# A change to a kernel

A Trainium2 kernel in raw Bass. Each change is traced through the code before it is run; then its result is given, and at the end why.

## The inputs

From the reference program:

~~~python
kernel_name = 'mk_prb_d1_jaxref_r4_2d4126'
~~~

The reference program's inputs, by name, type and shape:

~~~text
L0_attn_x: float32 [8, 512, 256]
L0_attn_W_q: float32 [256, 256]
L0_attn_b_q: float32 [256]
L0_attn_W_k: float32 [256, 256]
L0_attn_b_k: float32 [256]
L0_attn_W_v: float32 [256, 256]
L0_attn_b_v: float32 [256]
L0_attn_W_o: float32 [256, 256]
L0_attn_b_o: float32 [256]
L0_attn_rel_k_table: float32 [5, 16]
L0_attn_rel_v_table: float32 [5, 16]
L0_ffn_W_r: float32 [256, 256]
L0_ffn_W_k: float32 [256, 256]
L0_ffn_W_v: float32 [256, 256]
L0_ffn_mu_r: float32 [256]
L0_ffn_mu_k: float32 [256]
~~~

## The kernel

This version passes the check below. Parts that the changes do not touch are left out, as marked.

~~~python
# ... lines 1 to 4 stand in the diff
F16 = mybir.dt.float16
F32R = mybir.dt.float32r
I32 = mybir.dt.int32
ALU = mybir.AluOpType
ACT = mybir.ActivationFunctionType
P = 128
HEADS, HD = 16, 16
CH = 2
GROUP = 4
STEPS = 8
SLOTS = 8
# ... lines 16 to 21 stand in the diff
ROOT_GUESS = 0x5F3759DF
NEWTON = 3
KEY_AT = [768, 0, 512, 384]
HEAD_COLS = 1280
# ... lines 26 to 33 left out
MAX_BANK = [n % 3 for n in range(STEPS * SLOTS - 1)] + [1]
JOBS = [
# ... lines 36 to 64 left out
BANK_OF = {(what, which): bank for what, which, _, _, bank, _ in JOBS}
class Batch:
# ... lines 67 to 73 left out
    def parity(self):
        return self.offset % 2
    def real(self, batches):
        return self.register is not None or 0 <= self.offset < batches
    def is_first(self, offset):
        return self.register is None and self.offset == offset
    def index(self):
        return self.offset if self.register is None else self.register * 2 + self.offset
class Count:
    def __init__(self, sem, n, first, unit=1):
        self.sem, self.n, self.first, self.unit = sem, n, first, unit
    def after(self, it, pos):
        fixed = (self.n * (it.offset - self.first[0]) + pos - self.first[1] + 1) * self.unit
        if it.register is None:
            return self.sem, max(fixed, 0)
        assert fixed > 0, "an event before the first, in the loop"
        return self.sem, it.register * (2 * self.n * self.unit) + fixed
    def happened(self, it, pos):
        return it.register is not None or (it.offset, pos) >= self.first
def rwkv_attention_block(nc, x, W_q, b_q, W_k, b_k, W_v, b_v, W_o, b_o, rel_k, rel_v, W_r, W_fk, W_fv,
                         mu_r, mu_k, out):
    BATCHES, SEQ, E = x.shape
    TB = SEQ // P
    NG = HEADS // GROUP
# ... lines 98 to 100 left out
    with ExitStack() as ctx:
# ... lines 102 to 105 left out
        w_v, w_o, w_rT, w_fvT = (sb(n, [P, CH, E]) for n in ("w_v", "w_o", "w_rT", "w_fvT"))
# ... lines 107 to 110 left out
        rel_v_all = sb("rel_v_all", [P, 3, HD])
        b_o_all = sb("b_o_all", [P, E])
        v_bias = sb("v_bias", [P, 3, E])
# ... lines 114 to 126 left out
        yT = turns[:, :].rearrange("p (c n) -> p c n", n=SEQ)
        xf = sb("xf", [P, CH, SEQ + 1])
        dx = sb("dx", [P, CH, SEQ])
        xr = sb("xr", [P, CH, SEQ])
        xk = dx
# ... lines 132 to 137 left out
        band = [sb(f"band{i}", [P, TB, 2, HEADS]) for i in range(2)]
        v0 = [sb(f"v0_{i}", [P, TB, HEADS, 2 * HD]) for i in range(2)]
        v_own = [sb(f"v_own{i}", [P, TB, E]) for i in range(2)]
        v_prev = [sb(f"v_prev{i}", [P, TB, E]) for i in range(2)]
        v_next = band_prod[:, 0, :, :].rearrange("p c n -> p (c n)").rearrange("p (t n) -> p t n", n=E)
        ffn_act = sb("ffn_act", [P, CH, SEQ])
        gate = sb("gate", [P, TB, E])
        q_stack = [sb(f"q_stack{g}", [P, GROUP, SEQ], F16) for g in range(NG)]
        k_stack = [sb(f"k_stack{g}", [P, GROUP, SEQ], F16) for g in range(NG)]
# ... lines 147 to 151 left out
        b_v_all = staging[:, 9 * E:10 * E]
# ... lines 153 to 169 left out
        bank = [ctx.enter_context(nc.psum_tensor(f"bank{i}", [P, 512], F32)) for i in range(8)]
        max_bank, fill_bank, o_bank, spare = bank[0:3], bank[3:5], bank[5], bank[6:8]
        weights_in = [sem(f"w_{n}_in") for n in ("q", "k", "v", "o", "ffn")]
        rows_in = sem("rows_in")
        consts_ready, vconsts_ready, turned_weights, cols_made = (
            sem(n) for n in ("consts_ready", "vconsts_ready", "turned_weights", "cols_made"))
        weights_taken, cols_taken, rows_ready, zeros_ready, w_halved = (
            sem(n) for n in ("weights_taken", "cols_taken", "rows_ready", "zeros_ready", "w_halved"))
        pool_waited, dve_waited, sp_waited = sem("pool_waited"), sem("dve_waited"), sem("sp_waited")
        def count(name, n, first, unit=1):
            return Count(sem(name), n, first, unit)
        x_loaded = count("x_loaded", 1, (-2, 0), 16)
# ... lines 182 to 194 left out
        split_stored = [count(f"split_stored{c}", 4, (-1, 0), 16) for c in range(CH)]
        stack_loaded = [count(f"stack_loaded{g}", 6, (0 if g == 3 else -1, 0), 16) for g in range(NG)]
        pairs_summed = count("pairs_summed", 1, (-1, 0))
        pairs_taken = count("pairs_taken", 1, (-1, 0))
# ... lines 199 to 205 stand in the diff
        x_high_made = count("x_high_made", 2, (-1, 0))
        xk_high_made = count("xk_high_made", 2, (-1, 0))
        x_rested = count("x_rested", 2, (-1, 0))
        xk_halved = count("xk_halved", 2, (-1, 0))
        xk_rested = count("xk_rested", 2, (-1, 0))
        mixed = count("mixed", 4, (-1, 0))
        ffn_k_made = count("ffn_k_made", 2, (-1, 0))
        relu_made = count("relu_made", 2, (-1, 0))
# ... lines 214 to 220 stand in the diff
        residual_copied = count("residual_copied", 2, (-1, 0))
        max_scored = count("max_scored", 64, (-1, 40))
        max_taken = count("max_taken", 64, (-1, 40))
        beside_made = count("beside_made", 3, (-1, 0))
# ... lines 225 to 229 left out
        m_row = [count(f"m_row{g}", 1, (-1 if g == 0 else 0, 0), 16) for g in range(NG)]
# ... lines 231 to 236 left out
        band_values = count("band_values", 4, (0, 1))
# ... lines 238 to 241 left out
        y_turned = count("y_turned", 2, (1, 0))
        yT_stored = count("yT_stored", 2, (1, 0))
        o_made = count("o_made", 2, (1, 0))
# ... lines 245 to 251 stand in the diff
                if n < 0:
                    n, at = n + len(JOBS), at - 1
                what, _, ahead, pos, b, _ = JOBS[n]
                if b == bank and (at.offset < -1 or (at + ahead).real(BATCHES)):
                    return last_read[what].after(at, pos)
# ... lines 257 to 265 left out
        def has_ln(it):
            return it.register is not None or it.offset <= 6
# ... lines 268 to 275 left out
        TAIL = {0: (-1, 2), 2: (-1, 3), 4: (0, 0), 6: (0, 1)}
        TAKE = (5, 21, 38, 51)
# ... lines 278 to 281 left out
        def _(sp):
            def load_weights():
                for n, (src, dst) in enumerate(((W_q, w_whole[0]), (W_k, w_whole[1]), (W_v, w_v), (W_o, w_o))):
                    sp.dma_start(dst[:, :, :], src.rearrange("(c p) n -> p c n", p=P)).then_inc(weights_in[n], 16)
# ... lines 286 to 288 left out
            def load_stack(it, g):
                c, half = g // 2, g % 2
# ... lines 291 to 293 left out
                sp.sem_inc(sp_waited, 1)
                if it.register is not None or it.offset >= 0:
                    sp.wait_ge(*scored.after(it, 10 * g + 9))
                both = "(h r) t -> r h t"
                sp.dma_start(q_stack[g][0:32, :, :], q_src.rearrange(both, r=32)).then_inc(stack_loaded[g].sem, 16)
                sp.dma_start(k_stack[g][0:32, :, :], k_src.rearrange(both, r=32)).then_inc(stack_loaded[g].sem, 16)
                sp.dma_start(k_stack[g][32:64, :, :], k_src.rearrange(both, r=32)).then_inc(stack_loaded[g].sem, 16)
                halves = q_src.rearrange("(h l e) t -> l e h t", l=2, e=HD)
                sp.dma_start(q_stack[g][32:48, :, :], halves[1]).then_inc(stack_loaded[g].sem, 16)
                sp.dma_start(q_stack[g][48:64, :, :], halves[0]).then_inc(stack_loaded[g].sem, 16)
                sp.dma_start(q_stack[g][64:65, :, :], q_stack[g][65:66, :, :]).then_inc(stack_loaded[g].sem, 16)
            def store_split(it, c):
                for n, (src, dst, half, ready) in enumerate((
                        (qh, split_q, 0, q_taken), (ql, split_q, 1, q_low),
                        (kh, split_k, 0, k_high), (kl, split_k, 1, k_low))):
                    if n == 0 and (it.register is not None or it.offset >= 0):
                        for g in (2 * c, 2 * c + 1):
                            sp.wait_ge(*stack_loaded[g].after(it if g == 3 else it - 1, 5))
                            sp.sem_inc(sp_waited, 1)
                    sp.wait_ge(*ready.after(it, c))
                    sp.dma_start(dst[c].rearrange("(h l e) t -> h l e t", l=2, e=HD)[:, half, :, :],
                                 src[:, c, :]).then_inc(split_stored[c].sem, 16)
            def body(it):
                nxt, late = it + 1, it - 1
                if it.real(BATCHES):
                    load_stack(late, 3)
                if has_ln(it):
                    if it.register is not None or it.offset > -2:
                        sp.wait_ge(*ln_step.after(late, 0))
                        sp.sem_inc(sp_waited, 1)
                    if it.register is not None or it.offset >= 0:
                        sp.wait_ge(*residual_copied.after(late, 1))
                    ahead = it + 2
                    where = ahead.offset if it.register is None else ahead.index() % BATCHES
                    sp.dma_start(x_nat[it.parity][:, :, :], x_rows[bass.ds(where, 1)].rearrange("o p t e -> p (o t) e")
                                 if it.register is not None else x_rows[where]).then_inc(x_loaded.sem, 16)
# ... lines 330 to 336 stand in the diff
                    store_split(it, 1)
                    load_stack(it, 1)
                if late.real(BATCHES):
                    for j in range(2):
                        sp.wait_ge(*summed.after(it, j))
                        at = late.index()
                        dst = (out_rows[bass.ds(at, 1)].rearrange("o p t e -> p (o t) e")
# ... lines 344 to 350 stand in the diff
                    sp.dma_start(prev[1:113, :, :], v_next[0:112, :, :]).then_inc(v_shifted.sem, 16)
                    sp.dma_start(prev[113:128, :, :], v_next[112:127, :, :]).then_inc(v_shifted.sem, 16)
                    sp.dma_start(prev[0:1, 1:TB, :], v_next[127:128, 0:TB - 1, :]).then_inc(v_shifted.sem, 16)
                    load_stack(it, 2)
            iterations(sp, body)
            for j in range(2):
                sp.wait_ge(*out_stored[j].after(Batch(BATCHES), 0))
        @block.gpsimd
        def _(pool):
# ... lines 360 to 365 left out
            nc.gpsimd.affine_select(out=head_ones[:, :], in_=head_ones[:, :], compare_op=ALU.is_ge, fill=0.0,
                                    base=0, pattern=[[-HD, 32]], channel_multiplier=1).then_inc(consts_ready, 1)
# ... lines 368 to 370 left out
            nc.gpsimd.affine_select(out=head_ones[:, :], in_=head_ones[:, :], compare_op=ALU.is_ge, fill=0.0,
                                    base=HD - 1, pattern=[[HD, 32]], channel_multiplier=-1).then_inc(consts_ready, 1)
# ... lines 373 to 376 left out
            for i in range(2):
                nc.gpsimd.memset(v_prev[i][0:1, 0, :], 0.0).then_inc(consts_ready, 1)
                nc.gpsimd.memset(v0[i][:, :, :, HD:2 * HD], 1.0).then_inc(consts_ready, 1)
# ... lines 380 to 386 stand in the diff
                nc.gpsimd.tensor_tensor(ql[:, c, :], qf[:, c, :], qh[:, c, :], ALU.subtract).then_inc(q_low.sem, 1)
            def split_k_low(it, c):
                pool.wait_ge(*k_high.after(it, c))
                pool.wait_ge(*split_stored[c].after(it - 1, 3))
                nc.gpsimd.tensor_tensor(kl[:, c, :], kf[:, c, :], kh[:, c, :], ALU.subtract).then_inc(k_low.sem, 1)
# ... lines 392 to 402 stand in the diff
                            nc.gpsimd.tensor_tensor(x_low[:, c, :], xf[:, c, 1:SEQ + 1], x_high[:, c, :].bitcast(F32),
                                                    ALU.subtract).then_inc(x_rested.sem, 1)
                        for c in range(CH):
                            pool.wait_ge(*xf_stored.after(it, c))
                            if c == 0:
                                pool.wait_ge(*ffn_k_made.after(it - 1, 1))
                            nc.gpsimd.tensor_tensor(dx[:, c, :], xf[:, c, 0:SEQ], xf[:, c, 1:SEQ + 1],
                                                    ALU.subtract).then_inc(dx_made.sem, 1)
                    if s == 1 and it.real(BATCHES):
# ... lines 412 to 422 stand in the diff
                        split_q_low(it, 1)
                    if it.real(BATCHES):
                        g, i0 = s // 2, 2 * (s % 2)
                        pr = probs[g % 2][:, i0:i0 + 2, :]
                        for j, f in ((0, 2), (1, 3), (3, 3), (2, 4)):
                            pool.wait_ge(*probs_made.after(it, 5 * s + f))
                            pool.sem_inc(pool_waited, 1)
                            width = P if j == TB - 1 else P + 1
                            part = pr[:, :, KEY_AT[j]:KEY_AT[j] + width]
                            nc.gpsimd.affine_select(out=part, in_=part, compare_op=ALU.is_ge, fill=0.0, base=-2,
                                                    pattern=[[0, 2], [1, width]],
# ... lines 434 to 439 stand in the diff
                            nc.gpsimd.tensor_tensor(x_low[:, c, :], xk[:, c, :], x_high[:, c, :].bitcast(F32),
                                                    ALU.subtract).then_inc(xk_rested.sem, 1)
                    if s in BAND and (it + BAND[s][0]).real(BATCHES):
                        at, g = it + BAND[s][0], BAND[s][1]
                        pos = g + 1
                        e_own = band_exp[g][:, 0].rearrange("p h t -> p t h")
                        e_prev = band_exp[g][:, 1].rearrange("p h t -> p t h")
                        hs = slice(GROUP * g * HD, GROUP * (g + 1) * HD)
                        own = v_own[at.parity][:, :, hs].rearrange("p t (h d) -> p t h d", d=HD)
# ... lines 449 to 455 stand in the diff
                                                ALU.add).then_inc(band_step.sem, 1)
                        nc.gpsimd.tensor_tensor(band_a[:, :, :, :], own, e_own.unsqueeze(3).to_broadcast(wide),
                                                ALU.mult).then_inc(band_step.sem, 1)
                        nc.gpsimd.tensor_tensor(band_b[:, :, :, :], prev, e_prev.unsqueeze(3).to_broadcast(wide),
                                                ALU.mult).then_inc(band_step.sem, 1)
                        pool.wait_ge(*band_step.after(at, 3 * pos + 2))
                        nc.gpsimd.tensor_tensor(band_v[:, :, :, :], band_a[:, :, :, :], band_b[:, :, :, :],
                                                ALU.add).then_inc(band_values.sem, 1)
                    if s in (5, 6) and nxt.real(BATCHES):
# ... lines 465 to 467 left out
                        w = w_sum[nxt.parity][:, 2 * j:2 * j + 2, :]
                        nc.gpsimd.tensor_tensor(w, x_nat[nxt.parity][:, 2 * j:2 * j + 2, :],
                                                b_o_all[:, :].unsqueeze(1).to_broadcast([P, 2, E]),
                                                ALU.add).then_inc(residual_copied.sem, 1)
                    if s == 7 and nxt.real(BATCHES):
                        pool.wait_ge(*ffn_v_taken.after(it, 1))
                        w = w_sum[nxt.parity][:, 0:2, :]
                        nc.gpsimd.tensor_tensor(w, w, gate[:, 0:2, :], ALU.add).then_inc(ffn_added.sem, 1)
            iterations(pool, body)
        @block.scalar
        def _(act):
            for part, src in ((rows[0:1, 0, :], b_q), (b_k_row[:, :], b_k), (mu_rows[0:1, 0, :], mu_r),
                              (mu_rows[0:1, 1, :], mu_k)):
                act.dma_start(part, src.rearrange("(o n) -> o n", o=1)).then_inc(rows_in, 16)
            act.dma_start(rel_row[:, :, :], rel_k[0:3, :].rearrange("(o r) d -> o r d", o=1)).then_inc(rows_in, 16)
            act.dma_start(rel_v_all[:, :, :],
                           rel_v[0:3, :].rearrange("(o r) d -> o r d", o=1).to_broadcast([P, 3, HD])).then_inc(rows_in, 16)
            act.dma_start(b_v_all[:, :], b_v.rearrange("(o n) -> o n", o=1).to_broadcast([P, E])).then_inc(rows_in, 16)
            act.dma_start(b_o_all[:, :], b_o.rearrange("(o n) -> o n", o=1).to_broadcast([P, E])).then_inc(rows_in, 16)
            def take_weights():
# ... lines 488 to 494 stand in the diff
                                     ACT.Copy).then_inc(cols_taken, 1)
                act.wait_ge(cols_taken, 1)
            def take_gate(it, j):
                act.wait_ge(*gate_made.after(it, j))
                act.wait_ge(*ffn_added.after(it if j else it - 1, 1 - j))
                nc.scalar.activation(gate[:, 2 * j:2 * j + 2, :],
                                     spare[BANK_OF["gate", j]][:, :].rearrange("p (t n) -> p t n", t=2),
                                     ACT.Tanh, scale=0.5).then_inc(gate_taken.sem, 1)
            def body(it):
                nxt, late = it + 1, it - 1
                for s in range(STEPS):
                    for k in range(SLOTS):
                        n = SLOTS * s + k
                        if k == 0 and s in TAIL and (it + TAIL[s][0]).real(BATCHES):
                            at, g = it + TAIL[s][0], TAIL[s][1]
                            act.wait_ge(*o_added.after(at, g + 1))
                            act.wait_ge(*heads_turned.after(at, g + 1))
                            nc.scalar.activation(oT[:, :], o_bank[:, :], ACT.Copy).then_inc(o_taken.sem, 1)
# ... lines 513 to 516 left out
                        if n in (1, 4) and nxt.real(BATCHES):
# ... lines 518 to 521 left out
                            nc.scalar.activation(xf[:, c, 1:SEQ + 1], spare[BANK_OF["xf", c]][:, :],
                                                 ACT.Copy).then_inc(xf_stored.sem, 1)
                        if n in (3, 7, 35, 37) and nxt.real(BATCHES):
# ... lines 525 to 528 left out
                            nc.scalar.activation(x_high[:, c, :], cut[:, :],
                                                 ACT.Copy).then_inc(done.sem, 1)
# ... lines 531 to 568 left out
                        if s in SETTLE and (it + SETTLE[s][0]).real(BATCHES):
                            at, g = it + SETTLE[s][0], SETTLE[s][1]
                            if k == 3:
                                act.wait_ge(*band_shifted.after(at, g - 1))
                                act.wait_ge(*band_values.after(at - 1, g + 1))
                                nc.scalar.activation(band_exp[g][:, :, :, :], band_arg[g][:, :, :, :], ACT.Exp,
                                                     scale=SCALE).then_inc(band_exped.sem, 1)
# ... lines 576 to 588 left out
                        if n in range(44, 49) and has_ln(it):
# ... lines 590 to 599 left out
                            if n > 44:
                                t = n - 45
                                act.wait_ge(*centred.after(it, t))
                                last = nc.scalar.activation(xn[:, t, :], xn[:, t, :], ACT.Copy, scale=rstd[:, t:t + 1])
                                if t == TB - 1:
                                    last.then_inc(xn_made.sem, 1)
                        if n == 57 and nxt.real(BATCHES):
                            take_gate(it, 0)
                        if k in FILL_SLOT and it.real(BATCHES):
# ... lines 609 to 613 left out
                            if f == 4:
                                dst = probs[g % 2][:, i0:i0 + 2, KEY_AT[2]:KEY_AT[2] + 256]
                                src = fill_bank[b][:, :].rearrange("p (h w) -> p h w", h=2)
                            else:
                                h, j, _ = parts[0]
                                dst = probs[g % 2][:, i0 + h, KEY_AT[j]:KEY_AT[j] + 512]
                                src = fill_bank[b][:, :]
                            nc.scalar.activation(dst, src, ACT.Exp, scale=SCALE).then_inc(probs_made.sem, 1)
                if nxt.real(BATCHES):
# ... lines 623 to 625 left out
        def _(dve):
            def start_setup():
                dve.wait_ge(rows_in, 8 * 16)
                per_head = "p (h d) -> p h d"
                first_rel = rel_row[:, 0, :].unsqueeze(1).to_broadcast([1, HEADS, HD])
                nc.vector.tensor_tensor(rows[0:1, 1, :].rearrange(per_head, d=HD),
                                        b_k_row[:, :].rearrange(per_head, d=HD), first_rel, ALU.add)
                for n, r in ((2, 2), (3, 1)):
                    nc.vector.tensor_tensor(rows[0:1, n, :].rearrange(per_head, d=HD),
                                            rel_row[:, r, :].unsqueeze(1).to_broadcast([1, HEADS, HD]), first_rel,
                                            ALU.subtract)
# ... lines 637 to 646 stand in the diff
                nc.vector.tensor_scalar(part.bitcast(I32), whole[:, :, :].bitcast(I32), HIGH_BITS, None,
                                        ALU.bitwise_and).then_inc(w_halved, 1)
                dve.wait_ge(w_halved, 3 * n + 1)
                nc.vector.tensor_copy(high[:, :, :], part).then_inc(w_halved, 1)
                dve.wait_ge(w_halved, 3 * n + 2)
                nc.vector.tensor_tensor(low[:, :, :], whole[:, :, :], high[:, :, :].bitcast(F32),
                                        ALU.subtract).then_inc(w_halved, 1)
            def halve_x(it, c, src, made, done):
                dve.wait_ge(*(x_high_made if made is xf_stored else xk_high_made).after(it, c - 1))
                if made is xf_stored:
# ... lines 657 to 661 left out
            def finish_setup():
                dve.wait_ge(vconsts_ready, 3)
                dve.wait_ge(consts_ready, 15)
                dve.wait_ge(cols_taken, 1)
            def take_heads(it, s):
                at, g = it + TAIL[s][0], TAIL[s][1]
                src = spare[BANK_OF["heads", g]][:, :].rearrange("p (t h d) -> p t h d", t=TB, h=GROUP)
                dve.wait_ge(*heads_turned.after(at, g + 2))
                dve.wait_ge(*band_values.after(at, g + 1))
                dve.wait_ge(*y_made.after(at, g + 1))
                nc.vector.tensor_tensor(denom[:, :, :], src[:, :, :, HD],
                                        band_sum[:, :, :].rearrange("p h t -> p t h"),
# ... lines 674 to 681 stand in the diff
                                        num[:, :, :, :], inv[:, :, :].unsqueeze(3).to_broadcast([P, TB, GROUP, HD]),
                                        ALU.mult).then_inc(y_made.sem, 1)
            def root_step_at(it, n):
                bits = mybir.dt.int32
                dve.wait_ge(*(root_step.after(it, n - 1) if n else ln_aggr.after(it, 0)))
                if n == 0:
                    nc.vector.tensor_scalar(neg_mean[:, :], mean_var[:, :, 0], -1.0, None, ALU.mult)
                    made = nc.vector.tensor_scalar(var_eps[:, :], mean_var[:, :, 1], EPS, None, ALU.add)
# ... lines 690 to 692 left out
                elif n == 2:
                    made = nc.vector.tensor_scalar(rstd[:, :].bitcast(bits), root_a[:, :].bitcast(bits), -1,
                                                   ROOT_GUESS, ALU.mult, ALU.add)
# ... lines 696 to 702 left out
                if n == 3 * NEWTON + 2:
                    dve.wait_ge(*root_step.after(it, n))
                    dve.sem_inc(ln_step.sem, 1)
            def settle_max(it, s):
# ... lines 707 to 711 left out
                nc.vector.scalar_tensor_tensor(m16[g][:, :, :], mx[g][:, :, :], -1.0 / M_UNIT, apart,
                                               ALU.mult, ALU.min).then_inc(m_rounded.sem, 1)
            def prepare_band(it, n):
                scores = band[(it + 1).parity]
                if n == 0:
                    dve.wait_ge(*band_taken.after(it, 0))
# ... lines 718 to 725 left out
            def shift_band(it, s):
# ... lines 727 to 730 left out
                for n in range(2):
                    last = nc.vector.scalar_tensor_tensor(band_arg[g][:, n], m16[g][:, :, :], M_UNIT,
                                                          pair[:, :, n, :].rearrange("p t h -> p h t"),
                                                          ALU.mult, ALU.add)
                last.then_inc(band_shifted.sem, 1)
            def body(it):
                nxt, late = it + 1, it - 1
                for s in range(STEPS):
                    for k in range(SLOTS):
                        n = SLOTS * s + k
                        if it.is_first(-1):
# ... lines 742 to 745 left out
                                    halve_weights(w)
                            if n == 29:
                                dve.wait_ge(weights_taken, 2)
# ... lines 749 to 768 stand in the diff
                                dve.wait_ge(*k_high.after(it, c))
                                dve.wait_ge(*q_taken.after(it, c))
                                dve.wait_ge(*pairs_summed.after(late, 0))
                                dve.wait_ge(*v_shifted.after(late, 2))
                                nc.vector.scalar_tensor_tensor(band_prod[:, 0, c, :], kf[:, c, :], cols[:, 2, c:c + 1],
                                                               qf[:, c, :], ALU.add, ALU.mult)
                            else:
                                nc.vector.scalar_tensor_tensor(band_prod[:, 1, c, 1:SEQ], kf[:, c, 0:SEQ - 1],
                                                               cols[:, 3, c:c + 1], qf[:, c, 1:SEQ],
                                                               ALU.add, ALU.mult).then_inc(k_taken.sem, 1)
                        if n in (2, 6) and nxt.real(BATCHES):
                            c = n // 6
                            halve_x(it, c, xf[:, c, 1:SEQ + 1], xf_stored, x_halved)
# ... lines 782 to 812 stand in the diff
                            dve.wait_ge(*ffn_added.after(late, 0))
                            w = w_sum[late.parity][:, 2 * j:2 * j + 2, :]
                            nc.vector.tensor_tensor(w, w,
                                                    spare[BANK_OF["o", j]][:, :].rearrange("p (t n) -> p t n", t=2),
                                                    ALU.add).then_inc(summed.sem, 1)
                        if n in (49, 55) and nxt.real(BATCHES):
                            c = (n - 49) // 6
# ... lines 820 to 833 stand in the diff
                            for t in range(TB):
                                last = nc.vector.bn_aggr(mean_var[:, t, :], stats[:, t, :])
                            last.then_inc(ln_aggr.sem, 1)
                        if n in range(30, 30 + 3 * NEWTON + 3) and has_ln(it):
                            root_step_at(it, n - 30)
                        if n in (51, 52, 53) and nxt.real(BATCHES):
                            prepare_band(it, n - 51)
                        at, pair = max_target(it, s)
                        if at.real(BATCHES):
# ... lines 843 to 845 left out
                            dve.sem_inc(dve_waited, 1)
                            nc.vector.tensor_tensor_reduce(out=max_bank[MAX_BANK[n]][:, 0:width], in0=max_bank[MAX_BANK[n]][:, 0:width],
                                                           in1=key_mask[:, SEQ - width:SEQ], scale=1.0,
# ... lines 849 to 853 left out
        def _(pe):
            def turn_weights():
                pe.wait_ge(weights_in[4], 3 * 16)
                pe.wait_ge(cols_taken, 1)
                for n in range(3):
                    for ci in range(CH):
                        for di in range(CH):
                            at = E * di + P * ci
                            last = nc.tensor.transpose(bank[3 + n][:, E * ci + P * di:E * ci + P * (di + 1)],
                                                       probs[0][:, n, at:at + P], ident[:, :])
                    last.then_inc(turned_weights, 1)
            def turn_rows():
                pe.wait_ge(rows_ready, 1)
                for r in range(6):
                    for c in range(CH):
                        last = nc.tensor.matmul(o_bank[:, CH * r + c:CH * r + c + 1], rows[0:1, r, P * c:P * (c + 1)],
                                                one[:, :], start=True, stop=True)
                last.then_inc(cols_made, 1)
            def wait_for_setup(n):
# ... lines 873 to 879 left out
                    pe.wait_ge(w_halved, 6)
                if n == 26:
                    turn_weights()
# ... lines 883 to 890 stand in the diff
            def spare_work(it, job, n):
                what, which, ahead, pos, b, parts = JOBS[job]
                of, late, dst = it + ahead, it - 1, spare[b]
                token_blocks = dict(v=(w_v, xf, 1, v_made), o=(w_o, yT, 0, o_made), gate=(w_rT, xr, 0, gate_made),
                                    ffn_v=(w_fvT, ffn_act, 0, ffn_v_made))
                channel_blocks = dict(q=(0, q_made), k=(1, k_made), ffn_k=(2, ffn_k_made))
                if n == 0:
                    pe.wait_ge(*spare_free(job, it))
                if what in token_blocks:
                    if n == 0:
                        if what == "o":
                            pe.wait_ge(*yT_stored.after(it, 1))
                        if what == "ffn_v":
                            pe.wait_ge(*ffn_k_taken.after(it if which == 0 else late, 1))
                        if what == "gate":
# ... lines 906 to 908 left out
                    weights, src, first, done = token_blocks[what]
                    t, ci = n // 2, n % 2
                    at = first + P * (2 * which + t)
                    last = nc.tensor.matmul(dst[:, E * t:E * (t + 1)], src[:, ci, at:at + P], weights[:, ci, :],
                                            start=(ci == 0), stop=(ci == CH - 1))
                    if n == 3:
                        last.then_inc(done.sem, 1)
                elif what in channel_blocks:
                    if n == 0:
                        pe.wait_ge(*(xk_rested if what == "ffn_k" else x_rested).after(it, 1))
# ... lines 919 to 922 left out
                    last = nc.tensor.matmul(dst[:, :], weights[:, ci, P * which:P * (which + 1)],
                                            src[:, ci, :], start=(n == 0), stop=(n == 3 * CH - 1))
                    if n == 3 * CH - 1:
                        last.then_inc(done.sem, 1)
                elif what == "heads":
                    pe.wait_ge(*o_taken.after(of, which + 2))
                    for t in range(TB):
                        last = nc.tensor.transpose(dst[:, P * t:P * (t + 1)], oT[:, P * t:P * (t + 1)], ident[:, :])
# ... lines 931 to 936 left out
                elif what == "xf":
                    pe.wait_ge(*xn_made.after(late, 0))
                    for t in range(TB):
                        last = nc.tensor.transpose(dst[:, P * t:P * (t + 1)], xn[:, t, P * which:P * (which + 1)], ident[:, :])
                    last.then_inc(xn_turned.sem, 1)
                elif what == "yT":
                    pe.wait_ge(*y_made.after(late, 5))
                    for t in range(TB):
                        last = nc.tensor.transpose(dst[:, P * t:P * (t + 1)], y[:, t, P * which:P * (which + 1)], ident[:, :])
                    last.then_inc(y_turned.sem, 1)
                elif what == "pairs":
                    pe.wait_ge(*k_taken.after(it, 1))
                    for a in range(2):
                        for c in range(CH):
                            at = 32 * (2 * a + c)
                            last = nc.tensor.matmul(dst[at:at + 32, :], head_ones[:, :], band_prod[:, a, c, :],
                                                    start=True, stop=True, skip_group_check=True)
                    last.then_inc(pairs_summed.sem, 1)
                elif what == "band":
                    pe.wait_ge(*pairs_taken.after(it, 0))
                    for t in range(TB):
                        last = nc.tensor.transpose(dst[:, P * t:P * (t + 1)], pair_rows[:, P * t:P * (t + 1)], ident[:, :])
                    last.then_inc(band_turned.sem, 1)
            def body(it):
                for s in range(STEPS):
                    for k in range(SLOTS):
# ... lines 963 to 973 left out
                        if k in FILL_SLOT and it.real(BATCHES):
# ... lines 975 to 979 left out
                            for h, j, col in parts:
                                last = nc.tensor.matmul(fill_bank[b][:, col:col + SEQ - P * j],
                                                        k_stack[g][:, i0 + h, P * j:P * (j + 1)],
                                                        q_stack[g][:, i0 + h, P * j:SEQ], start=True, stop=True)
                            last.then_inc(scored.sem, 1)
                        at = it if s >= 2 else it - 1
                        if k in (2, 5) and at.real(BATCHES):
                            g = (s - 2) // 2 % NG
                            j = 2 * (s % 2) + (k - 2) // 3
                            if j == 0:
# ... lines 990 to 996 stand in the diff
                                                        probs[g % 2][:, i, KEY_AT[j]:KEY_AT[j] + SEQ - P * j],
                                                        start=(j == 0), stop=(j == TB - 1), skip_group_check=True)
                            if j == TB - 1:
                                last.then_inc(o_added.sem, 1)
                        for job, (_, _, ahead, _, _, slots) in enumerate(JOBS):
                            if (it + ahead).real(BATCHES):
                                for part, slot in enumerate(slots):
                                    if slot == 8 * s + k:
                                        spare_work(it, job, part)
# ... lines 1006 to 1009 left out
def kernel(**inputs):
    import numpy as _np
# ... lines 1012 to 1025 left out
~~~

## The check

Each version is built for the chip and then run in the instruction-level simulator with its race detector on. The run must end, and the outputs must be finite and agree with the reference within bounds. A version can fail by a data race, a semaphore race, a deadlock, NaN or inf, wrong values, a read of memory that it has not written, or a refusal by the build. The simulator fills memory that was never written with NaN and refuses most reads of bytes that still belong to an earlier tile.

## Change 1, to the kernel above

~~~diff
--- before.py
+++ after.py
@@ -1,4 +1,5 @@
 from contextlib import ExitStack
+import numpy as np
 import concourse.bass as bass
 from concourse import mybir
 F32 = mybir.dt.float32
@@ -16,6 +17,7 @@
 LEAD = 3
 SCALE = 0.25
 M_UNIT = 64.0
+TWO_UNITS = float(np.full(2, M_UNIT, np.float16).view(np.float32)[0])
 MASKED = -1e30
 HIGH_BITS = -4096
 EPS = 1e-5
@@ -199,7 +201,8 @@
         band_turned = count("band_turned", 1, (-1, 0))
         band_taken = count("band_taken", 1, (-1, 0))
         v_made = count("v_made", 2, (-1, 0))
-        v_stored = count("v_stored", 2, (-1, 0))
+        v_taken = count("v_taken", 2, (-1, 0))
+        v_own_made = count("v_own_made", 2, (-1, 0))
         v_shifted = count("v_shifted", 3, (-1, 0), 16)
         dx_made = count("dx_made", 2, (-1, 0))
         x_halved = count("x_halved", 2, (-1, 0))
@@ -214,7 +217,6 @@
         ffn_k_taken = count("ffn_k_taken", 2, (-1, 0))
         gate_made = count("gate_made", 2, (-1, 0))
         gate_taken = count("gate_taken", 2, (-1, 0))
-        gate_ready = count("gate_ready", 2, (-1, 1))
         ffn_v_made = count("ffn_v_made", 2, (-1, 1))
         ffn_v_taken = count("ffn_v_taken", 2, (-1, 1))
         ffn_added = count("ffn_added", 2, (-1, 1))
@@ -245,7 +247,7 @@
         summed = count("summed", 2, (1, 0))
         out_stored = [count(f"out_stored{j}", 1, (1, 0), 16) for j in range(2)]
         last_read = dict(heads=heads_taken, ffn_v=ffn_v_taken, xf=xf_stored, q=q_taken, m=m_copied, k=k_high,
-                         pairs=pairs_taken, band=band_taken, yT=yT_stored, v=v_stored, o=summed, ffn_k=ffn_k_taken, gate=gate_taken)
+                         pairs=pairs_taken, band=band_taken, yT=yT_stored, v=v_taken, o=summed, ffn_k=ffn_k_taken, gate=gate_taken)
         def spare_free(job, it):
             n, at, bank = job - 1, it, JOBS[job][4]
             while True:
@@ -330,7 +332,7 @@
                 if it.is_first(-2):
                     load_weights()
                 if it.is_first(-1):
-                    sp.wait_ge(zeros_ready, NG)
+                    sp.wait_ge(zeros_ready, 2 * NG)
                 if nxt.real(BATCHES):
                     store_split(it, 0)
                     load_stack(it, 0)
@@ -344,7 +346,7 @@
                                if it.register is not None else out_rows[at])
                         sp.dma_start(dst[:, 2 * j:2 * j + 2, :], w_sum[late.parity][:, 2 * j:2 * j + 2, :]).then_inc(out_stored[j].sem, 16)
                 if nxt.real(BATCHES):
-                    sp.wait_ge(*v_stored.after(it, 1))
+                    sp.wait_ge(*v_taken.after(it, 1))
                     sp.sem_inc(sp_waited, 1)
                     sp.wait_ge(*band_values.after(it, 0))
                     prev = v_prev[nxt.parity]
@@ -380,7 +382,8 @@
             pool.wait_ge(consts_ready, 15)
             for g in range(NG):
                 nc.gpsimd.memset(q_stack[g][64:128, :, :].bitcast(F32), 0.0).then_inc(zeros_ready, 1)
-            pool.wait_ge(zeros_ready, NG)
+                nc.gpsimd.memset(k_stack[g][64:128, :, :].bitcast(F32), TWO_UNITS).then_inc(zeros_ready, 1)
+            pool.wait_ge(zeros_ready, 2 * NG)
             def split_q_low(it, c):
                 pool.wait_ge(*q_taken.after(it, c))
                 pool.wait_ge(*split_stored[c].after(it - 1, 3))
@@ -392,11 +395,6 @@
             def body(it):
                 nxt = it + 1
                 for s in range(STEPS):
-                    if s == 0 and it.real(BATCHES):
-                        pool.wait_ge(*gate_taken.after(it - 1, 1))
-                        pool.sem_inc(pool_waited, 1)
-                        g2 = gate[:, 2:4, :]
-                        nc.gpsimd.tensor_scalar(g2, g2, 0.5, 0.5, ALU.mult, ALU.add).then_inc(gate_ready.sem, 1)
                     if s == 0 and nxt.real(BATCHES):
                         for c in range(CH):
                             pool.wait_ge(*x_high_made.after(it, c))
@@ -412,11 +410,6 @@
                         pool.wait_ge(*ffn_v_taken.after(it, 0))
                         w = w_sum[it.parity][:, 2:4, :]
                         nc.gpsimd.tensor_tensor(w, w, gate[:, 2:4, :], ALU.add).then_inc(ffn_added.sem, 1)
-                    if s == 7 and nxt.real(BATCHES):
-                        pool.wait_ge(*gate_taken.after(it, 0))
-                        pool.sem_inc(pool_waited, 1)
-                        g2 = gate[:, 0:2, :]
-                        nc.gpsimd.tensor_scalar(g2, g2, 0.5, 0.5, ALU.mult, ALU.add).then_inc(gate_ready.sem, 1)
                     if s in (2, 3) and nxt.real(BATCHES):
                         split_k_low(it, s - 2)
                     if s == 2 and nxt.real(BATCHES):
@@ -434,6 +427,16 @@
                                                     channel_multiplier=-1).then_inc(probs_masked.sem, 1)
                     if s == 1 and nxt.real(BATCHES):
                         split_q_low(it, 0)
+                    if s in (4, 6) and nxt.real(BATCHES):
+                        j = (s - 4) // 2
+                        pool.wait_ge(*v_taken.after(it, j))
+                        if j == 0:
+                            pool.wait_ge(*band_values.after(it, 0))
+                        nc.gpsimd.tensor_tensor(
+                            v_own[nxt.parity][:, 2 * j:2 * j + 2, :].rearrange("p t (h d) -> p t h d", d=HD),
+                            v0[nxt.parity][:, 2 * j:2 * j + 2, :, 0:HD],
+                            v_bias[:, 2, :].rearrange("p (h d) -> p h d", d=HD).unsqueeze(1).to_broadcast([P, 2, HEADS, HD]),
+                            ALU.add).then_inc(v_own_made.sem, 1)
                     if s == 4 and nxt.real(BATCHES):
                         for c in range(CH):
                             pool.wait_ge(*xk_high_made.after(it, c))
@@ -449,7 +452,7 @@
                         prev = v_prev[at.parity][:, :, hs].rearrange("p t (h d) -> p t h d", d=HD)
                         wide = [P, TB, GROUP, HD]
                         pool.wait_ge(*band_exped.after(at, g - 1))
-                        pool.wait_ge(*v_stored.after(at - 1, 1))
+                        pool.wait_ge(*v_own_made.after(at - 1, 1))
                         pool.wait_ge(*v_shifted.after(at - 1, 2))
                         pool.wait_ge(*heads_taken.after(at, g + 1))
                         nc.gpsimd.tensor_tensor(band_sum[:, :, :], band_exp[g][:, 0], band_exp[g][:, 1],
@@ -488,7 +491,7 @@
                 for n, dst in enumerate((w_rT, w_whole[2], w_fvT)):
                     act.wait_ge(turned_weights, n + 1)
                     nc.scalar.activation(dst[:, :, :], bank[3 + n][:, :].rearrange("p (c n) -> p c n", c=CH),
-                                         ACT.Copy).then_inc(weights_taken, 1)
+                                         ACT.Copy, scale=0.5 if dst is w_fvT else 1.0).then_inc(weights_taken, 1)
             def take_cols():
                 act.wait_ge(cols_made, 1)
                 nc.scalar.activation(cols[:, :, :], o_bank[:, 0:12].rearrange("p (a c) -> p a c", c=CH),
@@ -637,10 +640,10 @@
                 nc.vector.tensor_scalar(rows[0:1, 4:6, :], mu_rows[:, :, :], -1.0, 1.0, ALU.mult,
                                         ALU.add).then_inc(rows_ready, 1)
                 for r in range(3):
-                    nc.vector.tensor_tensor(v_bias[:, r, :].rearrange(per_head, d=HD),
-                                            b_v_all[:, :].rearrange(per_head, d=HD),
-                                            rel_v_all[:, r, :].unsqueeze(1).to_broadcast([P, HEADS, HD]),
-                                            ALU.add).then_inc(vconsts_ready, 1)
+                    wide = lambda n: rel_v_all[:, n, :].unsqueeze(1).to_broadcast([P, HEADS, HD])
+                    first = wide(2) if r == 2 else b_v_all[:, :].rearrange(per_head, d=HD)
+                    nc.vector.tensor_tensor(v_bias[:, r, :].rearrange(per_head, d=HD), first, wide(r % 2),
+                                            ALU.subtract if r == 2 else ALU.add).then_inc(vconsts_ready, 1)
             def halve_weights(n):
                 whole, high, low = w_whole[n], w_high[n], w_low[n]
                 part = cut[:, :].rearrange("p (c n) -> p c n", c=CH)
@@ -674,8 +677,12 @@
                                         ALU.add).then_inc(head_step.sem, 1)
                 nc.vector.tensor_tensor(num[:, :, :, :], src[:, :, :, 0:HD], band_v[:, :, :, :],
                                         ALU.add).then_inc(heads_taken.sem, 1)
+            def invert(it, s):
+                at, g = it + TAIL[s][0], TAIL[s][1]
                 dve.wait_ge(*head_step.after(at, 2 * g + 4))
                 nc.vector.reciprocal(inv[:, :, :], denom[:, :, :]).then_inc(head_step.sem, 1)
+            def normalise(it, s):
+                at, g = it + TAIL[s][0], TAIL[s][1]
                 dve.wait_ge(*heads_taken.after(at, g + 2))
                 dve.wait_ge(*head_step.after(at, 2 * g + 5))
                 nc.vector.tensor_tensor(y[:, :, GROUP * g * HD:GROUP * (g + 1) * HD].rearrange("p t (h d) -> p t h d", d=HD),
@@ -749,20 +756,20 @@
                                 halve_weights(2)
                             if n == 10:
                                 finish_setup()
-                            if n in (15, 16, 20, 24):
-                                g = (15, 16, 20, 24).index(n)
-                                nc.vector.memset(k_stack[g][64:128, :, :], M_UNIT).then_inc(vconsts_ready, 1)
-                        if n in TAKE and (it + TAIL[s][0]).real(BATCHES):
-                            take_heads(it, s)
+                        for part, lag in ((take_heads, 0), (invert, 1), (normalise, 2)):
+                            begun = (n - lag) // SLOTS
+                            if n - lag in TAKE and (it + TAIL[begun][0]).real(BATCHES):
+                                part(it, begun)
                         if s in SETTLE and k < 2 and (it + SETTLE[s][0]).real(BATCHES):
                             (settle_max, shift_band)[k](it, s)
                         if n in (9, 62) and (it + n // 62).real(BATCHES):
                             at, j, pos = (it, 1, 0) if n == 9 else (nxt, 0, 1)
                             dve.wait_ge(*ffn_v_made.after(it, pos))
-                            dve.wait_ge(*gate_ready.after(it, pos))
-                            nc.vector.tensor_tensor(gate[:, 2 * j:2 * j + 2, :], gate[:, 2 * j:2 * j + 2, :],
-                                                    spare[BANK_OF["ffn_v", j]][:, :].rearrange("p (t n) -> p t n", t=2),
-                                                    ALU.mult).then_inc(ffn_v_taken.sem, 1)
+                            dve.wait_ge(*gate_taken.after(at - 1, j))
+                            half = gate[:, 2 * j:2 * j + 2, :]
+                            nc.vector.scalar_tensor_tensor(half, half, 1.0,
+                                                           spare[BANK_OF["ffn_v", j]][:, :].rearrange("p (t n) -> p t n", t=2),
+                                                           ALU.add, ALU.mult).then_inc(ffn_v_taken.sem, 1)
                         if n in (18, 19, 26, 27) and nxt.real(BATCHES):
                             c, part = (n - 18) // 8, (n - 18) % 8
                             if part == 0:
@@ -782,31 +789,29 @@
                         if n in (34, 35) and nxt.real(BATCHES):
                             c = n - 34
                             halve_x(it, c, xk[:, c, :], None, xk_halved)
-                        if n in (13, 14, 15, 16) and nxt.real(BATCHES):
-                            c = (n - 13) % 2
-                            dst, row = (xr, 4) if n < 15 else (xk, 5)
+                        if n in (13, 15, 20, 24) and nxt.real(BATCHES):
+                            c = (13, 15, 20, 24).index(n) % 2
+                            dst, row = (xr, 4) if n < 20 else (xk, 5)
                             dve.wait_ge(*dx_made.after(it, c))
-                            if n >= 15:
+                            if n >= 20:
                                 dve.wait_ge(*mixed.after(it, c))
                             nc.vector.scalar_tensor_tensor(dst[:, c, :], dx[:, c, :], cols[:, row, c:c + 1],
                                                            xf[:, c, 1:SEQ + 1], ALU.mult,
                                                            ALU.add).then_inc(mixed.sem, 1)
-                        if n in (31, 32, 33, 46, 47, 48) and nxt.real(BATCHES):
+                        if n in (31, 32, 46, 47) and nxt.real(BATCHES):
                             j, r = (n - 31) // 15, (n - 31) % 15
                             src = spare[BANK_OF["v", j]][:, :].rearrange("p (t h d) -> p t h d", t=2, h=HEADS)
                             if r == 0:
                                 dve.wait_ge(*v_made.after(it, j))
                             if n == 31:
                                 dve.wait_ge(*pairs_summed.after(it, 0))
-                                dve.wait_ge(*band_values.after(it, 0))
                             ts = slice(2 * j, 2 * j + 2)
                             dst = (v0[nxt.parity][:, ts, :, 0:HD],
-                                   v_next[:, ts, :].rearrange("p t (h d) -> p t h d", d=HD),
-                                   v_own[nxt.parity][:, ts, :].rearrange("p t (h d) -> p t h d", d=HD))[r]
+                                   v_next[:, ts, :].rearrange("p t (h d) -> p t h d", d=HD))[r]
                             bias = v_bias[:, r, :].rearrange("p (h d) -> p h d", d=HD).unsqueeze(1)
                             last = nc.vector.tensor_tensor(dst, src, bias.to_broadcast([P, 2, HEADS, HD]), ALU.add)
-                            if r == 2:
-                                last.then_inc(v_stored.sem, 1)
+                            if r == 1:
+                                last.then_inc(v_taken.sem, 1)
                         if n in (40, 44) and late.real(BATCHES):
                             j = (n - 40) // 4
                             dve.wait_ge(*o_made.after(it, j))
@@ -820,14 +825,14 @@
                             dve.wait_ge(*relu_made.after(it, c))
                             nc.vector.scalar_tensor_tensor(ffn_act[:, c, :], spare[BANK_OF["ffn_k", c]][:, :], 0.0,
                                                            ffn_act[:, c, :], ALU.max, ALU.mult).then_inc(ffn_k_taken.sem, 1)
-                        if n in (20, 22, 23, 28) and has_ln(it):
-                            t = (20, 22, 23, 28).index(n)
+                        if n in (10, 11, 12, 14) and has_ln(it):
+                            t = (10, 11, 12, 14).index(n)
                             if t == 0:
                                 dve.wait_ge(*x_loaded.after(it, 0))
                             last = nc.vector.bn_stats(stats[:, t, :], x_nat[it.parity][:, t, :])
                             if t == TB - 1:
                                 last.then_inc(ln_step.sem, 1)
-                        if n == 29 and has_ln(it):
+                        if n == 17 and has_ln(it):
                             dve.wait_ge(*xn_made.after(late, 0))
                             dve.wait_ge(*ln_step.after(it, 0))
                             dve.sem_inc(dve_waited, 1)
@@ -883,8 +888,8 @@
                     pe.wait_ge(weights_in[2], 16)
                     pe.wait_ge(weights_in[3], 16)
                 if n == 40:
-                    pe.wait_ge(zeros_ready, NG)
-                    pe.wait_ge(vconsts_ready, NG + 3)
+                    pe.wait_ge(zeros_ready, 2 * NG)
+                    pe.wait_ge(vconsts_ready, 3)
                 if n == 46:
                     pe.wait_ge(w_halved, 9)
                     pe.wait_ge(weights_taken, 3)
@@ -990,7 +995,7 @@
                                 pe.wait_ge(*probs_masked.after(at, 8 * g + 7))
                                 pe.wait_ge(*o_taken.after(at, g + 1))
                                 if g == 0:
-                                    pe.wait_ge(*v_stored.after(at - 1, 1))
+                                    pe.wait_ge(*v_taken.after(at - 1, 1))
                             for i in range(GROUP):
                                 last = nc.tensor.matmul(o_bank[32 * i:32 * (i + 1), P * j:SEQ],
                                                         v0[at.parity][:, j, GROUP * g + i, :],
~~~

### Trace

1. Hunks in order.
- numpy import and `TWO_UNITS`.
- `v_stored` becomes `v_taken` and `v_own_made`; `gate_ready` goes. The semaphore total is unchanged.
- `last_read["v"]` is `v_taken`. SP waits for `zeros_ready` 2*NG and for `v_taken`.
- Pool memsets `k_stack[g][64:128]`, drops both gate scalings, adds the `v_own` add at s 4 and 6, and waits `v_own_made` before the band work.
- ACT scales `w_fvT` by 0.5.
- `v_bias[:, 2]` becomes a difference.
- `take_heads` splits into three parts at lags 0, 1, 2. DVE loses its `k_stack` memsets.
- The gate product becomes `(gate+1)*ffn_v`.
- Mixes move to 13, 15, 20, 24. DVE keeps two v writes per half. `bn_stats` moves to 10, 11, 12, 14 and `bn_aggr` to 17.
- PE waits for `zeros_ready` 8, `vconsts_ready` 3, and `v_taken`.

2. Does `TWO_UNITS` put the same bytes? 64.0 in fp16 is 0x5400, so two give 0x54005400, a finite fp32 near 2.2e12. The F32 bitcast of an F16 [64, 4, 512] slice is the form that the q memset beside it uses. Rows 64 to 127 then all hold 64.0, as before. SP's printed stack loads touch only k rows 0 to 63.

3. Setup counts. Pool now increments `zeros_ready` twice per g, 8 in all; Pool, SP and PE all wait for 8. `vconsts_ready` gets only the three `v_bias` increments; `finish_setup` waits 3 and PE at n=40 waits 3. PE's first use of `k_stack` is max scoring, whose count starts at (-1, 40), the slot of that wait. Could a setup view share bytes with `k_stack`? `staging` reaches column 10*E, 10 KiB in fp32, against 4 KiB per stack; its defining line is left out.

4. Values of v. For r=2, `first = wide(2)` and `wide(r % 2)` is `wide(0)`, with subtract: rel2 - rel0. For r=0 and r=1 the sums are b_v+rel0 and b_v+rel1. Pool computes v0 + (rel2-rel0) = v+b_v+rel2, the old `v_own`. The lambda is called within its own trip.

5. Values of the gate. Old: (0.5*tanh+0.5)*ffn_v. New: (tanh+1)*(0.5*ffn_v), because `scale=0.5 if dst is w_fvT`. Only the `ffn_v` job uses `w_fvT`. The new DVE instruction has one PSUM tensor input and an fp32 SBUF output, which is legal; `gate` is updated in place with the same pattern.

6. Order on `gate`. At n=9, `at=it, j=1` waits `gate_taken.after(it-1, 1)`, the wait that Pool had. At n=62, `at=nxt, j=0` waits `gate_taken.after(it, 0)`, the n=57 event. First trip it=-1: n=62 asks for 2*0+0-0+1 = 1, which ACT gives at n=57. At it=0, n=9: `after(-1, 1)` = 2, given after ACT's loop. Pool reads `gate` after `ffn_v_taken`. ACT rewrites it after `ffn_added`: half 0 after (it-1, 1), half 1 after (it, 0), which match the Pool reads.

7. What else did the removed gate waits carry? `xr` is overwritten at n=13 while PE's gate job of it-1 may read it. The chain was `gate_ready` to `gate_taken` to `gate_made`; n=9 now waits on `gate_taken` (it-1, 1) directly, so it holds. On Pool, `x_low` still follows `x_high_made` and `dx` still waits `xf_stored` and `ffn_k_made.after(it - 1, 1)`.

8. DVE dropped `band_values.after(it, 0)` at n=31. It guarded `v_own`, which Pool now writes under the same wait. Did it also guard `v0[nxt.parity]`, read by PE for batch it-1? At n=21 `take_heads` for g=3 of it-1 waits `heads_turned`, which follows `o_taken` and thus all o matmuls of that batch. It also waits `band_values.after(it-1, 4)`: 4*(it-1)+4-1+1 equals 4*it, the same as `after(it, 0)`. The removed wait was redundant there. At it=-1 and 0 both counts clamp to 0 and no old reader exists.

9. Order of the new Pool add. DVE writes v0 at 31 and 46, v_next at 32 and 47; `v_taken` rides on the second. The DVE queue is strict FIFO and the second operation's completion follows the first's, so both the v0 write and both PSUM reads are covered; PE may then reuse the bank. Pool waits `v_taken.after(it, j)`. `v_bias` predates that increment on DVE. The next write of this v0 slot is two trips later, after `take_heads` has waited on `band_values`, whose instructions wait `v_own_made.after(at - 1, 1)`. Pool inputs are SBUF with three free dims. Each core works on its own partitions, and the band reads are semaphore-ordered too.

10. Can Pool block itself? At s=4 it waits for g=3 of batch it-1. That Pool work must already serve DVE n=21, two steps earlier; `BAND` is left out. Its work for batch nxt needs `band_exped`, which follows `prepare_band` at 51 to 53, thus after the s=6 add in Pool order. DVE reaches 32 before Pool ends s=4, and 47 before s=6; DVE's `take_heads` waits on Pool at 38 and 51 come after the increments at 32 and 47 respectively. No cycle shows.

11. Split heads. TAKE 5, 21, 38, 51 give `begun` 0, 2, 4, 6 at every lag, all keys of `TAIL`; the `and` stops other n. Parts run at 5/6/7, 21/22/23, 38/39/40, 51/52/53. The order of `head_step` increments stays denom, reciprocal, with waits 2g+4 and 2g+5. The next `take_heads` waits `y_made`, so num and denom are not overwritten early. Could PE's yT, two slots later served, close a cycle with the max jobs at 22? The yT slots are left out; printed lines do not show one.

12. Mixes. Index%2 gives c = 0, 1, 0, 1; the xk mix at 20 and 24 waits `mixed` pos 0 and 1, after the xr readers of dx. `halve_x` of xk is at 34 and 35, still later. `finish_setup` at 10 precedes `cols`.

13. Layer-norm. At n=10 `x_loaded.after(it, 0)` depends on SP's waits for trip it-1 (`scored` of late, `ln_step`, `residual_copied`), all behind DVE. n=17 waits `ln_step` (it, 0), given at 14. `mean_var` is next read at n=30 after `ln_aggr`; `root_step_at` for the previous trip ended at 41. SP's reload of x waits `ln_step.after(late, 0)`, still the stats event.

14. Weighing: no fault follows from the printed lines. The riskiest access is Pool's read of `v0` and write of `v_own`, closed by `pool.wait_ge(*v_taken.after(it, j))` and the `band_values` wait. The remaining risk is a cycle over hidden job slots after the delayed `y_made`. The forecast is a pass.

Verdict before the run: it passes the check (chance of passing: 82 in 100).

### Result

The version failed with a data race.

~~~text
RaceCondition: Single-core race (core 0)
READ(w_sum0) without proper synchronization with prior op WRITE(w_sum0) which is Pool instruction #40, but this READ is only synchronized with Pool instructions through #39.
Prior Instruction I-506 :  PL TensorTensor wait:S[x_loaded]>=16 out=[dt.float32@w_sum0_set:[[1024, 128], [1, 512]]] in=[dt.float32@x_nat0_set:[[1024, 128], [1, 512]], dt.float32@b_o_all_set:[[256, 128], [0, 2], [1, 256]]] op=AluOpType.add  update:S[residual_copied]++1
Current Instruction I-513 :  PL TensorTensor wait:S[ffn_v_taken]>=1 out=[dt.float32@w_sum0_set:[[1024, 128], [1, 512]]] in=[dt.float32@w_sum0_set:[[1024, 128], [1, 512]], dt.float32@gate_set:[[1024, 128], [1, 512]]] op=AluOpType.add  update:S[ffn_added]++1
~~~

## Trying a fix

The message names two Pool instructions: I-506, #40, writes w_sum0 and increments `residual_copied`; I-513 reads it after waiting `ffn_v_taken` >= 1, ordered only through #39. That is the s == 7 add. Before, DVE waited on `gate_ready`, which Pool incremented after the residual adds of s 5 and 6, so `ffn_v_taken` carried them back. Change 1 deleted that and DVE now waits on `gate_taken`, which says nothing of them; queue order does not supply the wait. The s == 1 add on columns 2:4 lost the same edge. A repair must wait on `residual_copied` pos 1 of the trip. Placed at s == 7, 2*(it+1)+2 counts both adds and also covers the s == 1 add of the next trip, so one line serves both.

~~~diff
--- before.py
+++ after.py
@@ -475,4 +475,5 @@
                     if s == 7 and nxt.real(BATCHES):
                         pool.wait_ge(*ffn_v_taken.after(it, 1))
+                        pool.wait_ge(*residual_copied.after(it, 1))
                         w = w_sum[nxt.parity][:, 0:2, :]
                         nc.gpsimd.tensor_tensor(w, w, gate[:, 0:2, :], ALU.add).then_inc(ffn_added.sem, 1)
~~~

In trip -1 the wait asks for 2, which Pool's own two adds give before s == 7, so it adds no cycle. Both writes are then ordered before the add at s == 7 and before the s == 1 add of the next trip; no later increment is pending at the wait. The risk is another edge that `gate_ready` carried, or one lost with the moved DVE work, hidden so far because this race came in the first trip. The printed lines show none. Chance of passing: 80 in 100.

The patched version passed the check.

The run confirms that the one wait on `residual_copied` cures the reported race and that no other fault appears; the patched version was not run on a chip. No run tested the s == 1 add alone. "A repair must wait on `residual_copied` pos 1" is too strong: pos 0 would serve at s == 7, with a separate wait at s == 1.

## Why change 1 failed

The deciding rule comes from the message: the check demands proper synchronization, a semaphore path or an explicit drain, from a Pool write to a later Pool read of it. Before the change, the `gate_ready` increments supplied that path through DVE, at s == 7 for half 0:2 and at s == 0 for half 2:4.

On a chip harm is unlikely. The Trainium skill's GPSIMD page names the danger as reading partitions that a different core wrote. Both operands span the same 128 partitions, so each core rereads its own share, with other Pool instructions between. The message is stricter than that page.

The trace in hindsight. Step 7 asked what the removed gate waits carried, but followed only `xr`, `x_low` and `dx`. It treated the blocks as waits alone, although each also held a Pool instruction with an increment.

Step 6 checked that "Pool reads `gate` after `ffn_v_taken`" and stopped at `gate`. The same instruction, `nc.gpsimd.tensor_tensor(w, w, gate[:, 0:2, :], ALU.add)`, also reads `w`, which no step visited.

The printed code showed the gap: Pool increments `residual_copied` at s in (5, 6), and no printed Pool line of the failing version waits on it. The `band_step` and `zeros_ready` waits show Pool waiting on its own results. The patched version adds such a wait for `residual_copied`.

Step 14 therefore ranked the `v0` and `v_own` access as the riskiest, although its waits are explicit. Its statement that no fault follows from the printed lines is false: they show both in-place adds and the loss of the `gate_ready` path to them.

To carry over. When a change removes an instruction that increments a semaphore, list every earlier read and write on that engine whose completion the increment vouched for. Then look for another path that orders each later conflicting access after them, same-engine in-place reads on Pool included.
